# A change to a kernel

A Trainium2 kernel in raw Bass. Each change is traced through the code before it is run; then its result is given, and at the end why.

## The inputs

From the reference program:

~~~python
kernel_name = 'mk_gnn_ffn_d2_gnn_r8_e9f0b8'
~~~

The reference program's inputs, by name, type and shape:

~~~text
x: float32 [6250, 256]
src: int32 [100000]
dst: int32 [100000]
edge_weight: float32 [100000]
L0_gnn_W1: float32 [256, 256]
L0_gnn_al1: float32 [2, 128]
L0_gnn_ar1: float32 [2, 128]
L0_gnn_b1: float32 [2, 128]
L0_gnn_W2: float32 [256, 256]
L0_gnn_al2: float32 [1, 256]
L0_gnn_ar2: float32 [1, 256]
L0_gnn_b2: float32 [1, 256]
L0_ffn_Wg: float32 [256, 8]
L0_ffn_bg: float32 [8]
L0_ffn_W1: float32 [8, 256, 512]
L0_ffn_b1: float32 [8, 512]
L0_ffn_W2: float32 [8, 512, 256]
L0_ffn_b2: float32 [8, 256]
L1_gnn_W1: float32 [256, 256]
L1_gnn_b1: float32 [256]
L1_gnn_W2: float32 [256, 256]
L1_gnn_b2: float32 [256]
L1_gnn_gamma: float32 [256]
L1_gnn_beta: float32 [256]
L1_ffn_Wr: float32 [256, 8]
L1_ffn_br: float32 [8]
L1_ffn_W1: float32 [8, 256, 512]
L1_ffn_b1: float32 [8, 512]
L1_ffn_W2: float32 [8, 512, 256]
L1_ffn_b2: float32 [8, 256]
L1_ffn_gamma: float32 [256]
L1_ffn_beta: float32 [256]
~~~

## The kernel

This version passes the check below. Parts that the changes do not touch are left out, as marked.

~~~python
import concourse.bass as bass
from concourse import mybir
from contextlib import ExitStack
F32 = mybir.dt.float32
BF16 = mybir.dt.bfloat16
I32 = mybir.dt.int32
I16 = mybir.dt.int16
ALU = mybir.AluOpType
ACT = mybir.ActivationFunctionType
AX = mybir.AxisListType
N, D, E = 6250, 256, 100000
HALVES = D // 128
TILE, GROUP_TILES, WIN = 128, 8, 80
GE = TILE * GROUP_TILES
GROUPS = -(-E // GE)
EP = GROUPS * GE
TILES = EP // TILE
NT, CT = 112, 4
CH = NT * CT
CHUNKS = -(-N // CH)
NP = CHUNKS * CH
NA = NP + WIN
PAD_DST = N
UNROLL = 8
PAIR_TILES = 2 * GROUP_TILES
MAX_STEPS = GROUPS + -(-NP // WIN)
LOOPS = (GROUPS - 2) // UNROLL
LONG_LOOPS = -(-(MAX_STEPS - 2) // UNROLL)
# ... lines 29 to 41 left out
BIG = 1.0e30
EXPERTS, HID = 8, 512
HC = HID // 128
# ... lines 45 to 55 stand in the diff
        self.nc, self.name, self.ctx, self.sems = nc, name, ExitStack(), []
    def __enter__(self):
        return self
# ... lines 59 to 64 left out
    def sb(self, name, shape, dt=F32):
        return self.ctx.enter_context(self.nc.sbuf_tensor(f"{self.name}_{name}", shape, dt))
    def ps(self, name, shape, dt=F32):
        return self.ctx.enter_context(self.nc.psum_tensor(f"{self.name}_ps_{name}", shape, dt))
    def sem(self, name):
        self.sems.append(self.nc.alloc_semaphore(f"{self.name}_s_{name}"))
        return self.sems[-1]
    def block(self):
        return self.ctx.enter_context(self.nc.Block())
def make_identity(nc, pool, ident, sem):
    pool.memset(ident[:, :], 0.0).then_inc(sem, 1)
    pool.wait_ge(sem, 1)
    pool.affine_select(out=ident[:, :], in_=ident[:, :], compare_op=ALU.not_equal, fill=1.0, base=0,
                       pattern=[[-1, 128]], channel_multiplier=1).then_inc(sem, 1)
def plan_steps(nc, io, keep, dram):
    with Phase(nc, "plan") as ph:
        per = GROUP_TILES
# ... lines 82 to 87 left out
        last = ph.sb("last", [128, GROUPS], I32)
# ... lines 89 to 120 left out
        loaded, cols_in, iotas, made, stored, tabs, nils, agg_clear = (
            ph.sem(n) for n in ("loaded", "cols_in", "iotas", "made", "stored", "tabs", "nils", "agg_clear"))
        idsem = ph.sem("idsem")
        block = ph.block()
# ... lines 125 to 151 left out
        def _(act):
            act.wait_ge(nils, 1)
            pieces = [(r, min(r + 1280, NODE_ROWS)) for r in range(0, NODE_ROWS, 1280)]
            for lo, hi in pieces:
                act.dma_start(dram["agg"][lo:hi, :].rearrange("(p r) w -> p (r w)", p=128),
                              nil[:, 0:(hi - lo) // 128 * AGG_W]).then_inc(agg_clear, 16)
            for t, w in ((dram["h2"], D + 1), (dram["x2"], D)):
                act.dma_start(t[NP:NODE_ROWS, :].rearrange("(p r) w -> p (r w)", p=128), nil[:, 0:LEAD * w]).then_inc(agg_clear, 16)
            act.wait_ge(agg_clear, 16 * (len(pieces) + 2))
# ... lines 161 to 287 left out
class SecondRows:
# ... lines 289 to 353 left out
    def turn(self, pe, v, k):
# ... lines 355 to 380 left out
    def scale(self, dve, v, k, turn):
        dve.wait_ge(self.agg_in[k], turn * 16 + 16)
        heads_of = self.a[k][:, :].rearrange("p (h w) -> p h w", w=HEAD_W)
        dve.tensor_scalar(self.inv[:, :], heads_of[:, :, HEAD_W - 1], 1e-30, None, ALU.max)
        dve.drain()
        dve.reciprocal(self.inv[:, :], self.inv[:, :])
        dve.drain()
        dve.wait_ge(self.turned2, v + 1)
        for hf in range(HALVES):
            dve.tensor_scalar(self.h[k][:, hf * 128:(hf + 1) * 128], heads_of[:, hf, 0:128], self.inv[:, hf:hf + 1], None, ALU.mult)
        dve.drain().then_inc(self.h_ready2, 1)
    def split(self, dve, v, k):
# ... lines 393 to 405 left out
def edge_walk(nc, keep, dram, name, table, heads, nodes=None):
    H, gat = max(heads, 1), heads > 0
    HW = D // H + 1
    HS = HW + 2 if gat else HW
# ... lines 410 to 414 left out
    with Phase(nc, name) as ph:
        Z = [ph.sb(f"rows{k}", [128, PT, RW]) for k in range(UNROLL // 2)]
        idx = [ph.sb(f"idx{k}", [128, GROUP_TILES], I32) for k in range(UNROLL)]
# ... lines 418 to 421 left out
        S = [ph.sb(f"whot{k}", [128, H, GROUP_TILES, WIN]) for k in range(HOTS)]
# ... lines 423 to 428 left out
        if gat:
# ... lines 430 to 456 left out
            X, L = ph.sb("x", [128, 2, H, CT1]), ph.sb("l", [128, 2, H, CT1])
            LOADS = 16 * (2 + 2 + 2 + 2)
            inputs = [ph.sem(f"inputs{k}") for k in range(INS)]
            (cols4, el_turned, ends_ready, ends_turned, ins_ready, ins_turned, max_ready, x_ready, w_ready,
             sp_tick, row_tick) = (ph.sem(n) for n in (
                 "cols4", "el_turned", "ends_ready", "ends_turned", "ins_ready", "ins_turned", "max_ready",
                 "x_ready", "w_ready", "sp_tick", "row_tick"))
        gathered = [ph.sem(f"gathered{k}") for k in range(UNROLL)]
# ... lines 465 to 472 stand in the diff
        AHEAD = 2
        def row_of(eng, v):
            return eng.value_load(keep["seqtab"][0:1, bass.ds(v, 1)], min_val=0, max_val=NODE_ROWS - TILE)
        def pairs_left(eng):
            return eng.value_load(keep["tail"][0:1, 1:2], min_val=LEAST_TAIL // 2, max_val=NODE_TILES // 2)
        def turns(eng):
            return eng.value_load(keep["n0tab"][0:1, STEP_TAB:STEP_TAB + 1], min_val=LOOPS, max_val=LONG_LOOPS)
# ... lines 480 to 483 left out
        if gat:
            @block.sync
            def _(sp):
                def load(p, q):
                    sp.wait_ge(cols4, p + 1)
                    sp.sem_inc(sp_tick, 1)
                    for j in range(2):
# ... lines 491 to 494 left out
                        sp.dma_start(erw[q][:, j, :], er_rows[bass.ds(n0, WIN), :]).then_inc(inputs[q], 16)
                        sp.dma_start(R[q][j * GROUP_TILES * H:(j + 1) * GROUP_TILES * H, :],
                                     dram[f"reset{H}"][bass.ds(g * (GROUP_TILES * H), GROUP_TILES * H), :]) \
                          .then_inc(inputs[q], 16)
# ... lines 499 to 512 stand in the diff
                if node:
                    node.start_sp(sp)
# ... lines 515 to 523 left out
                if node:
# ... lines 525 to 528 left out
                    with sp.Fori(0, left) as i:
# ... lines 530 to 532 left out
                        node.store(sp, i * 2 + (u + 1), 0, row_of(sp, i * 2 + (u + 1)))
                    node.store(sp, left * 2 + u, 1, row_of(sp, left * 2 + u))
                    node.finish_sp(sp, [left + (n * (PAIRS // 2) + 1)] * 2)
# ... lines 536 to 548 stand in the diff
                pool.sem_inc(pool_tick, 1)
                for t in range(GROUP_TILES):
                    pool.indirect_dma_start(
                        out=Z[k // 2][:, k % 2 * GROUP_TILES + t, :], out_offset=None, in_=table,
                        in_offset=bass.IndirectOffsetOnAxis(ap=idx[k][:, t:t + 1], axis=0)).then_inc(gathered[k], 16)
# ... lines 554 to 560 left out
        def _(act):
            def copy_idx(s, k):
                g = group(act, s)
                act.activation(idx[k][:, :], keep["src"][:, bass.ds(g * GROUP_TILES, GROUP_TILES)],
                               ACT.Copy).then_inc(idx_ready, 1)
# ... lines 566 to 573 left out
            def exps(p, q):
# ... lines 575 to 577 left out
                act.activation(W[q][:, :, :], Dd[:, :, :], ACT.Exp, scale=-1.0).then_inc(w_ready, 1)
                act.wait_ge(w_ready, p + 1)
                act.sem_inc(act_tick, 1)
            def scale(s, k, w):
                act.wait_ge(hot0_ready, s + 1)
                act.wait_ge(done8, s + (UNROLL + 1 - HOTS))
                for t in range(GROUP_TILES):
                    col = k % 2 * GROUP_TILES + t
                    last = act.activation(S[k % HOTS][:, H - 1, t, :], S0[k % HOTS][:, t, :], ACT.Copy,
                                          scale=w[:, H - 1, col:col + 1] if gat else weight[k][:, t:t + 1])
                last.then_inc(scaled_ready, 1)
            def window(s, k, started):
# ... lines 590 to 593 left out
                act.activation(wsb[k % 2][:, :], P[k % 2][0:WIN, 0:AW], ACT.Copy).then_inc(win_ready2, 1)
                act.wait_ge(win_ready2, s + 3)
                act.dma_start(agg[bass.ds(n0, WIN), 0:AW], wsb[k % 2][:, :]).then_inc(stored, 16)
# ... lines 597 to 599 left out
            act.wait_ge(consts, 1)
# ... lines 601 to 883 left out
def layer_norm_stats(dve, x, stats, mv):
    for t in range(CT):
        dve.bn_stats(stats[:, t, :], x[:, t, :])
    dve.drain()
    for t in range(CT):
        dve.bn_aggr(mv[:, t, :], stats[:, t, :])
    dve.drain()
    dve.tensor_scalar(mv[:, :, 1:2], mv[:, :, 1:2], LN_EPS, None, ALU.add)
def normalise(dve, out, x, mv, rstd):
    dve.reciprocal(rstd[:, :], mv[:, :, 1])
    dve.drain()
    for t in range(CT):
        dve.tensor_scalar(out[:, t, :], x[:, t, :], mv[:, t, 0:1], rstd[:, t:t + 1], ALU.subtract, ALU.mult)
# ... lines 897 to 908 left out
def chunk_rows(ap, c):
    return ap[bass.ds(c * CH, CH), :].rearrange("(t p) w -> p t w", p=NT)
def attention_rows(nc, io, keep, dram):
    H = 2
    HW = D // H + 1
    HS, AW = HW + 2, D + 2 * H
# ... lines 915 to 929 left out
        stats = ph.sb("stats", [NT, CT, 6])
        mv = ph.sb("mv", [NT, CT, 2])
        rstd = ph.sb("rstd", [NT, CT])
# ... lines 933 to 937 left out
        w_in, augmented, var_ready, std_ready, h_used2, tr_ready = (sems[n] for n in (
            "w_in", "augmented", "var_ready", "std_ready", "h_used2", "tr_ready"))
        tr_used1, hT_ready, z_tiles8, z_copied4, er_done = (sems[n] for n in (
            "tr_used1", "hT_ready", "z_tiles8", "z_copied4", "er_done"))
        h_ready, ones_set, stored2, zeros, tick, ptick = (sems[n] for n in (
            "h_ready", "ones_set", "stored2", "zeros", "tick", "ptick"))
        x_in, store = (sems["x_in0"], sems["x_in1"]), (sems["store0"], sems["store1"])
        block = ph.block()
        TURNS = CHUNKS // 2
# ... lines 947 to 1058 left out
def after_attention(nc, io, keep, dram):
    ident = keep["ident"]
    with Phase(nc, "post") as ph:
# ... lines 1062 to 1065 left out
        before = ph.sb("before", [NT, EXPERTS, EXPERTS])
# ... lines 1067 to 1069 left out
        x1 = [ph.sb(f"x1{k}", [NT, CT, D]) for k in range(2)]
        h = [ph.sb(f"h{k}", [NT, CT, D]) for k in range(2)]
        stats, mv, rstd = ph.sb("stats", [NT, CT, 6]), ph.sb("mv", [NT, CT, 2]), ph.sb("rstd", [NT, CT])
# ... lines 1073 to 1083 left out
        x_in, agg_in, store = (x_in0, x_in1), (agg_in0, agg_in1), (store0, store1)
        block = ph.block()
        TURNS = CHUNKS // 2
# ... lines 1087 to 1115 left out
        def _(act):
            act.wait_ge(w_in, 64)
            def std(c, k, used):
                act.wait_ge(var_ready, c + 1)
                act.activation(mv[:, :, 1:2], mv[:, :, 1:2], ACT.Sqrt).then_inc(std_ready, 1)
                act.wait_ge(tr_ready, c + 1)
                for hf in range(HALVES):
                    last = act.activation(hT[:, hf, :], psT[hf][:, 0:CH], ACT.Copy)
                last.then_inc(hT_ready, 1)
            pipeline(act, (std, 1))
        @block.tensor
        def _(pe):
            pe.wait_ge(w_in, 64)
            def gate(c, k, used):
                pe.wait_ge(hT_ready, c + 1)
# ... lines 1131 to 1140 left out
        def _(dve):
            dve.wait_ge(w_in, 64)
            def residual(c, k, used):
                dve.wait_ge(agg_in[k], used * 16 + 16)
# ... lines 1145 to 1149 left out
                dve.wait_ge(stored2, c + 1)
# ... lines 1151 to 1156 left out
                dve.drain().then_inc(var_ready, 1)
                dve.wait_ge(std_ready, c + 1)
# ... lines 1159 to 1181 left out
def dispatch(nc, io, keep, dram):
    TT = CHUNKS * CT
    with Phase(nc, "disp") as ph:
# ... lines 1185 to 1187 left out
        within = ph.sb("within", [NT, TT, EXPERTS])
        tot = ph.sb("tot", [NT, EXPERTS, TT])
        run = ph.sb("run", [NT, EXPERTS, TT])
        flat1 = ph.sb("flat1", [NT, EXPERTS * TT])
        cnt, cnti = ph.sb("cnt", [NT, EXPERTS]), ph.sb("cnti", [NT, EXPERTS], I32)
        blk, blki = ph.sb("blk", [NT, EXPERTS]), ph.sb("blki", [NT, EXPERTS], I32)
# ... lines 1194 to 1220 stand in the diff
            sp.dma_start(keep["blktab"][:, 0:MAX_BLOCKS], dram["blk"]).then_inc(tab, 16)
            sp.wait_ge(tab, 32)
# ... lines 1223 to 1250 stand in the diff
            pe.wait_ge(iot, 2)
# ... lines 1252 to 1257 stand in the diff
            dve.memset(flat1[:, :], 1.0)
# ... lines 1259 to 1264 stand in the diff
            dve.drain()
            dve.tensor_tensor_scan(run[:, :, :].rearrange("p e t -> p (e t)"), flat1[:, :],
                                   tot[:, :, :].rearrange("p e t -> p (e t)"), 0.0, ALU.mult, ALU.add)
# ... lines 1268 to 1292 left out
            dve.tensor_copy(keep["blktab"][:, MAX_BLOCKS:MAX_BLOCKS + 1], nbh[:, :])
            dve.tensor_scalar(keep["blktab"][:, MAX_BLOCKS + 1:MAX_BLOCKS + 2], nbh[:, :], 1.0, None, ALU.subtract)
# ... lines 1295 to 1297 left out
            dve.tensor_scalar(hi[:, :, :], pos[:, :, :], -float(SLOTS), None, ALU.add)
            dve.drain()
# ... lines 1300 to 1317 stand in the diff
    with Phase(nc, "exp") as ph:
        W1 = [ph.sb(f"w1{k}", [128, HALVES, HID]) for k in range(2)]
# ... lines 1320 to 1324 left out
        g = [ph.sb(f"g{k}", [128, HC, BLOCK]) for k in range(2)]
        y = [ph.sb(f"y{k}", [128, BT, D]) for k in range(2)]
# ... lines 1327 to 1335 stand in the diff
        pair = ph.sem("pair")
        block = ph.block()
        LOADS = 4 * 16
        def turns(eng):
            return eng.value_load(keep["blktab"][0:1, MAX_BLOCKS:MAX_BLOCKS + 1], min_val=1, max_val=MAX_BLOCKS // 2)
        def all_but_one(eng):
            return eng.value_load(keep["blktab"][0:1, MAX_BLOCKS + 1:MAX_BLOCKS + 2], min_val=1,
                                  max_val=MAX_BLOCKS // 2 - 1)
        def ahead(eng, front, back):
            m = all_but_one(eng)
            front(0, 0, 0)
            with eng.Fori(0, m) as i:
                back(i * 2, 0, i, lambda: front(i * 2 + 1, 1, i))
                back(i * 2 + 1, 1, i, lambda: front(i * 2 + 2, 0, i + 1))
            back(m * 2, 0, m, lambda: front(m * 2 + 1, 1, m))
# ... lines 1351 to 1362 stand in the diff
                sp.sem_inc(tick, 1)
                for to, ap in ((W1, io["ffn_W1"][one, :, :].rearrange("o (k p) n -> p (o k) n", p=128)),
                               (W2, io["ffn_W2"][one, :, :].rearrange("o (k p) n -> p (o k) n", p=128)),
                               (b1, io["ffn_b1"][one, :, :].rearrange("o p k -> (o p) k")),
# ... lines 1367 to 1386 stand in the diff
                for k in range(2):
                    b = i * 2 + k
                    for hc in range(HC):
                        act.wait_ge(hid_done, b * HC + (hc + 1))
                        act.activation(g[k][:, hc, :], psH[hc % 2][:, 0:BLOCK], ACT.Gelu, bias=b1[k][:, hc:hc + 1]) \
                           .then_inc(g_ready, 1)
        @block.tensor
# ... lines 1394 to 1400 stand in the diff
                                            h[k][:, t, hf * 128:(hf + 1) * 128], ident[:, :])
                last.then_inc(tr_done, 1)
            def products(b, k, turn, next_transposes):
                def down(hc):
                    pe.wait_ge(g_ready, b * HC + (hc + 1))
# ... lines 1406 to 1409 left out
                pe.wait_ge(ins[k], turn * LOADS + LOADS)
                pe.wait_ge(hT_ready, b + 1)
                for hc in range(HC):
# ... lines 1413 to 1415 left out
                    last.then_inc(hid_done, 1)
# ... lines 1417 to 1421 left out
                down(HC - 1).then_inc(y_done, 1)
            ahead(pe, transposes, products)
# ... lines 1424 to 1439 stand in the diff
                dve.wait_ge(y_ready, b + 1)
                dve.sem_inc(psy_used2, 1)
                dve.sem_inc(block_used2, 1)
            ahead(dve, copy, rows)
def combine(nc, io, keep, dram):
    with Phase(nc, "comb") as ph:
        x1 = [ph.sb(f"x1{k}", [NT, CT, D]) for k in range(2)]
        ya = [ph.sb(f"ya{k}", [NT, 2, CT, D]) for k in range(2)]
# ... lines 1448 to 1519 stand in the diff
    ident, acc, agg, table = keep["ident"], keep["acc"], dram["agg"], dram["h2"]
    with Phase(nc, "walk3") as ph:
        Z = [ph.sb(f"rows{k}", [128, PT, HW]) for k in range(PAIRS)]
        idx = [ph.sb(f"idx{k}", [128, GROUP_TILES], I32) for k in range(UNROLL)]
# ... lines 1524 to 1526 left out
        S = [ph.sb(f"whot{k}", [128, GROUP_TILES, WIN]) for k in range(HOTS)]
# ... lines 1528 to 1532 left out
        gathered = [ph.sem(f"gathered{k}") for k in range(UNROLL)]
        (idx_ready, local_ready, hot0_ready, hot_ready, scaled_ready, done8, win_ready2, stored, consts, pool_tick,
         act_tick, pe_tick, dve_tick, sp_tick) = (ph.sem(n) for n in (
# ... lines 1536 to 1544 left out
        h2, x2, x3, h3 = ([ph.sb(f"n_{n}{k}", [TILE, D]) for k in range(2)] for n in ("h2_", "x2_", "x3_", "h3_"))
# ... lines 1546 to 1550 left out
        y_ready1, beta_rows = ph.sem("n_y_ready1"), ph.sem("n_beta_rows")
        stats = ph.sb("n_stats", [TILE, 6])
        mv1, mv2 = ph.sb("n_mv1", [TILE, 2]), [ph.sb(f"n_mv2{k}", [TILE, 2]) for k in range(2)]
        rstd, rstd3, shift = (ph.sb("n_" + n, [TILE, 1]) for n in ("rstd", "rstd3", "shift"))
        psA, psH, psRX, psT = (ph.ps("n_" + n, [128, 512]) for n in ("mean", "hid", "rows", "t"))
        psR, psX = psRX[:, 0:D], psRX[:, D:2 * D]
        agg_in, rows_in, x_landed, h_landed = ([ph.sem(f"n_{n}{k}") for k in range(2)]
                                               for n in ("agg_in", "rows_in", "x_landed", "h_landed"))
        (w_in, mean_ready2, mean_turned1, meanT_ready1, hid_done1, g_ready1, msg_done2, var1, std1, x3_ready2, var2,
         std2, norm_ready, h3_ready2, turned2, acc_done1) = (ph.sem("n_" + n) for n in (
             "w_in", "mean_ready2", "mean_turned1", "meanT_ready1", "hid_done1", "g_ready1", "msg_done2", "var1",
             "std1", "x3_ready2", "var2", "std2", "norm_ready", "h3_ready2", "turned2", "acc_done1"))
        block = ph.block()
        def row_of(eng, v):
            return eng.value_load(keep["seqtab"][0:1, bass.ds(v, 1)], min_val=0, max_val=NODE_ROWS - TILE)
        def turns(eng):
            return (eng.value_load(keep["n0tab"][0:1, STEP_TAB:STEP_TAB + 1], min_val=LOOPS, max_val=LONG_LOOPS),
                    eng.value_load(keep["n0tab"][0:1, STEP_TAB + 1:STEP_TAB + 2], min_val=LOOPS - 1,
                                   max_val=LONG_LOOPS - 1))
# ... lines 1570 to 1594 left out
        def _(sp):
# ... lines 1596 to 1605 left out
            def nodes(base, half, c, on):
                k = c % 2
                if on[0]:
                    row = bass.ds(row_of(sp, base + c), TILE)
# ... lines 1610 to 1616 left out
                if on[2]:
                    row = bass.ds(row_of(sp, base + (c - 2)), TILE)
# ... lines 1619 to 1621 left out
                if on[3]:
                    row = bass.ds(row_of(sp, base + (c - 3)), TILE)
# ... lines 1624 to 1626 left out
            def pair(base, half, c, turn, on, ahead):
# ... lines 1628 to 1642 left out
            def gather(s, k):
                pool.wait_ge(done8, s + 1)
                pool.wait_ge(idx_ready, s + 1)
                pool.sem_inc(pool_tick, 1)
                for t in range(GROUP_TILES):
                    pool.indirect_dma_start(
                        out=Z[k // 2][:, k % 2 * GROUP_TILES + t, :], out_offset=None, in_=table,
                        in_offset=bass.IndirectOffsetOnAxis(ap=idx[k][:, t:t + 1], axis=0)).then_inc(gathered[k], 16)
# ... lines 1651 to 1667 left out
            def scale(s, k):
                act.wait_ge(hot0_ready, s + 1)
                act.wait_ge(done8, s + (UNROLL + 1 - HOTS))
                for t in range(GROUP_TILES):
                    last = act.activation(S[k % HOTS][:, t, :], S0[k % HOTS][:, t, :], ACT.Copy,
                                          scale=weight[k][:, t:t + 1])
                last.then_inc(scaled_ready, 1)
# ... lines 1675 to 1929 left out
        before = ph.sb("before", [1, EXPERTS, EXPERTS])
        iot = ph.sb("iota", [1, EXPERTS])
# ... lines 1932 to 1938 left out
        ps = ph.ps("lg", [128, 512])
        w_in, mean_ready, logits, e_in, e_out, w2, bc = (ph.sem(n) for n in (
            "w_in", "mean_ready", "logits", "e_in", "e_out", "w2", "bc"))
        block = ph.block()
        @block.sync
        def _(sp):
            for t, a in ((Wr[:, :, :], io["Wr"].rearrange("(k p) n -> p k n", p=128)), (br[:, :], io["br"]),
                         (before[:, :, :], io["before"][0:1]), (iot[:, :], io["iota8"])):
                sp.dma_start(t, a).then_inc(w_in, 16)
            sp.wait_ge(w_in, 64)
        @block.tensor
        def _(pe):
            pe.wait_ge(w_in, 64)
            pe.wait_ge(mean_ready, 1)
            for hf in range(HALVES):
                last = pe.matmul(ps[0:1, 0:EXPERTS], mean[:, hf:hf + 1], Wr[:, hf, :], start=hf == 0, stop=hf == 1)
            last.then_inc(logits, 1)
            pe.wait_ge(w2, 1)
            pe.matmul(ps[:, 64:66], ones[:, :], tw[:, :], start=True, stop=True).then_inc(bc, 1)
        @block.scalar
        def _(act):
            for n in range(3):
                act.wait_ge(e_in, n + 1)
                w = EXPERTS if n < 2 else 2
                act.activation((ex if n < 2 else tw)[:, 0:w], (sc if n < 2 else tw)[:, 0:w], ACT.Exp).then_inc(e_out, 1)
# ... lines 1964 to 2022 left out
def batch_ffn(nc, io, keep, dram, out):
    acc = keep["acc"]
    FT = 4
# ... lines 2026 to 2028 left out
    with Phase(nc, "ffn") as ph:
# ... lines 2030 to 2041 left out
        stats, mv, rstd = ph.sb("stats", [128, FT, 6]), ph.sb("mv", [128, FT, 2]), ph.sb("rstd", [128, FT])
# ... lines 2043 to 2048 left out
        rows_in, store = (rows_in0, rows_in1), (store0, store1)
        block = ph.block()
# ... lines 2051 to 2120 left out
        def _(pe):
            pe.sem_inc(g_used2, 2)
            pe.wait_ge(scaled, 1)
            def up(c, u, tiles):
# ... lines 2125 to 2128 left out
                last.then_inc(hid_done, 1)
            def down(c, u, tiles):
                q, hc = divmod(u, HC)
                pe.wait_ge(g_ready, c * UNITS + (u + 1))
# ... lines 2133 to 2146 left out
        def _(dve):
# ... lines 2148 to 2156 left out
            def finish(c, k, used, tiles):
                wide = [128, tiles, D]
# ... lines 2159 to 2170 left out
                dve.drain().then_inc(var_ready, 1)
                dve.wait_ge(std_ready, c + 1)
# ... lines 2173 to 2176 left out
                dve.wait_ge(stored2, c + 1)
# ... lines 2178 to 2184 left out
def program(nc, io, out):
    def scratch(name, shape, dt=F32):
        return nc.dram_tensor(name, shape, dt).ap()
    dram = {
        "n0": scratch("step_n0", [1, STEP_TAB], I32), "g": scratch("step_group", [1, STEP_TAB], I32),
        "n0f": scratch("step_n0f", [1, STEP_TAB]), "reset1": scratch("seg_reset", [TILES, TILE + 1]), "reset2": scratch("seg_reset_twice", [2 * TILES, TILE + 1]), "rr": scratch("tile_reset", [GROUPS, 4 * GROUP_TILES]),
        "dst16": scratch("dst16", [GROUPS, GE], I16),
        "z2": scratch("z_two_heads", [NP, AGG_W + 4]), "er2": scratch("er_two_heads", [NA, 6], BF16),
# ... lines 2193 to 2199 stand in the diff
    with Phase(nc, "keep") as kp:
        keep = {
            "ident": kp.sb("ident", [128, 128]), "src": kp.sb("src", [128, TILES], I32),
            "ew": kp.sb("ew", [128, TILES]), "dst": kp.sb("dst", [128, TILES]),
            "winx": kp.sb("winx", [128, WIN]), "n0tab": kp.sb("n0tab", [1, STEP_TAB + 2], I32),
            "gtab": kp.sb("gtab", [1, STEP_TAB], I32), "minus_n0B": kp.sb("minus_n0B", [128, STEP_TAB]),
# ... lines 2206 to 2212 stand in the diff
            "rows1": lambda: attention_rows(nc, io, keep, dram),
            "walk1": lambda: edge_walk(nc, keep, dram, "walk1", dram["z2"], 2, lambda ph: SecondRows(ph, io, keep, dram)),
# ... lines 2215 to 2238 left out
    before = np.tril(np.ones((EXPERTS, EXPERTS), np.float32), -1)
# ... lines 2240 to 2274 left out
~~~

## The check

Each version is built for the chip and then run in the instruction-level simulator with its race detector on. The run must end, and the outputs must be finite and agree with the reference within bounds. A version can fail by a data race, a semaphore race, a deadlock, NaN or inf, wrong values, a read of memory that it has not written, or a refusal by the build. The simulator fills memory that was never written with NaN and refuses most reads of bytes that still belong to an earlier tile.

## Change 1, to the kernel above

~~~diff
--- before.py
+++ after.py
@@ -45,11 +45,8 @@
 LN_EPS = 1e-5
 BLOCK = 256
 MAX_BLOCKS = (2 * NP + EXPERTS * (BLOCK - 1)) // BLOCK
-LEAST_BLOCKS = 2 * NP // BLOCK
 SLOTS = MAX_BLOCKS * BLOCK
-TAIL_ROWS = (SLOTS - LEAST_BLOCKS * BLOCK) // 128
-CLEAR_ROWS = 2 * -(-SLOTS // (2 * GROUPS))
-SLOTS_CLEARED = (LONG_LOOPS * UNROLL + 6) * CLEAR_ROWS
+SLOT_COLS = SLOTS // 128
 CAPACITY = float(-(-N * 5 // (4 * EXPERTS)))
 class Phase:
     def __init__(self, nc, name):
@@ -465,8 +462,6 @@
         (idx_ready, local_ready, hot0_ready, hot_ready, scaled_ready, done8, win_ready2, stored, consts, pool_tick, act_tick, pe_tick, dve_tick) = (
             ph.sem(n) for n in ("idx_ready", "local_ready", "hot0_ready", "hot_ready", "scaled_ready", "done8", "win_ready2", "stored", "consts",
                                 "pool_tick", "act_tick", "pe_tick", "dve_tick"))
-        if name == "walk1":
-            clear, cleared, filled = ph.sb("clear", [128, TAIL_ROWS * D]), ph.sem("cleared"), ph.sem("filled")
         node = nodes(ph) if nodes else None
         block = ph.block()
         PAIRS = UNROLL // 2
@@ -499,14 +494,6 @@
                         sp.dma_start(rr[q][:, :, :, j, :],
                                      dram["rr"][one, :].rearrange("o (c h t) -> o c h t", c=2, h=2)[:, :, 0:H, :]) \
                           .then_inc(inputs[q], 16)
-                        if name == "walk1":
-                            sp.dma_start(dram["hs"][bass.ds((p * 2 + j) * CLEAR_ROWS, CLEAR_ROWS), :]
-                                         .rearrange("(p r) w -> p (r w)", r=2),
-                                         clear[0:CLEAR_ROWS // 2, 0:2 * D]).then_inc(filled, 16)
-                if name == "walk1":
-                    sp.wait_ge(cleared, 1)
-                    sp.dma_start(dram["ys"][LEAST_BLOCKS * BLOCK:SLOTS, :].rearrange("(p r) w -> p (r w)", p=128),
-                                 clear[:, 0:TAIL_ROWS * D]).then_inc(filled, 16)
                 n = turns(sp)
                 for p in range(AHEAD + 1):
                     load(p, p)
@@ -536,13 +523,8 @@
                 for p in range(AHEAD):
                     sp.wait_ge(inputs[(1 + p) % INS], n * LOADS + LOADS)
                 sp.sem_inc(sp_tick, 1)
-                if name == "walk1":
-                    sp.wait_ge(filled, n * (16 * UNROLL) + (48 + 32 * AHEAD))
-                    sp.sem_inc(sp_tick, 1)
         @block.gpsimd
         def _(pool):
-            if name == "walk1":
-                pool.memset(clear[:, :], 0.0).then_inc(cleared, 1)
             def gather(s, k):
                 pool.wait_ge(done8, s + 1)
                 pool.wait_ge(idx_ready, s + 1)
@@ -1194,27 +1176,25 @@
         upto, bend, off = (ph.sb(n, [NT, EXPERTS]) for n in ("upto", "bend", "off"))
         pos = ph.sb("pos", [NT, TT, EXPERTS])
         hi = ph.sb("hi", [NT, TT, EXPERTS])
-        slot = ph.sb("slot", [NT, 2, TT])
+        slot, sloti = ph.sb("slot", [NT, TT, 2]), ph.sb("sloti", [NT, TT, 2], I32)
+        col, coli, row = ph.sb("col", [NT, TT, 2]), ph.sb("coli", [NT, TT, 2], I32), ph.sb("row", [NT, TT, 2])
+        tok, toki = ph.sb("tok", [NT, TT, 2]), ph.sb("toki", [NT, TT, 2], I32)
+        line, linei = ph.sb("line", [NT, 128]), ph.sb("linei", [NT, 128], I32)
+        trash, trashi = ph.sb("trash", [128, SLOT_COLS + 4]), ph.sb("trashi", [128, SLOT_COLS + 4], I32)
+        PER = 2 * CT
+        is_row = [ph.sb(f"is_row{k}", [NT, PER, 128]) for k in range(2)]
+        is_col = [ph.sb(f"is_col{k}", [NT, PER, SLOT_COLS]) for k in range(2)]
+        who, second, pad = (ph.sb(n, [128, SLOT_COLS]) for n in ("who", "second", "pad"))
         lane, lanef = ph.sb("lane", [NT, 1], I32), ph.sb("lanef", [NT, 1])
         ecmp, ecnt, ecnti = ph.sb("ecmp", [NT, EXPERTS]), ph.sb("ecnt", [NT, 1]), ph.sb("ecnti", [NT, 1], I32)
         nbi, nbh = ph.sb("nbi", [1, 1], I32), ph.sb("nbh", [1, 1], I32)
-        rows = [ph.sb(f"rows{k}", [NT, CT, D]) for k in range(2)]
-        idx = [ph.sb(f"idx{k}", [NT, 2 * CT], I32) for k in range(2)]
-        psW, psS = ph.ps("within", [NT, 512]), ph.ps("tot", [NT, 512])
-        names = "tri_in counted slots rows_in0 rows_in1 scattered0 scattered1 idx_ready sent2 tick tab iot ptick".split()
-        (tri_in, counted, slots, rows_in0, rows_in1, scattered0, scattered1, idx_ready, sent2, tick, tab, iot,
-         ptick) = (ph.sem(n) for n in names)
-        rows_in, scattered = (rows_in0, rows_in1), (scattered0, scattered1)
+        psW, psS, psL = ph.ps("within", [NT, 512]), ph.ps("tot", [NT, 512]), ph.ps("list", [128, 512])
+        names = "tri_in counted slots made listed2 tab iot consts tick".split()
+        tri_in, counted, slots, made, listed2, tab, iot, consts, tick = (ph.sem(n) for n in names)
         block = ph.block()
-        TURNS = CHUNKS // 2
         @block.sync
         def _(sp):
             sp.dma_start(tri[:, :], io["upper"]).then_inc(tri_in, 16)
-            with sp.Fori(0, TURNS) as i:
-                for k in range(2):
-                    sp.wait_ge(sent2, i * 2 + (k + 1))
-                    sp.sem_inc(tick, 1)
-                    sp.dma_start(rows[k][:, :, :], chunk_rows(dram["h"], i * 2 + k)).then_inc(rows_in[k], 16)
             sp.wait_ge(slots, 1)
             sp.dma_start(dram["blk"].rearrange("o (p c) -> (o p) c", c=1), ecnti[0:MAX_BLOCKS, :]).then_inc(tab, 16)
             sp.wait_ge(tab, 16)
@@ -1223,28 +1203,10 @@
         @block.gpsimd
         def _(pool):
             pool.iota(lane[:, :], pattern=[[0, 1]], base=0, channel_multiplier=1).then_inc(iot, 1)
-            pool.wait_ge(slots, 1)
-            with pool.Fori(0, TURNS) as i:
-                for k in range(2):
-                    pool.wait_ge(rows_in[k], i * 16 + 16)
-                    pool.wait_ge(idx_ready, i * 2 + (k + 1))
-                    pool.sem_inc(ptick, 1)
-                    for q in range(2):
-                        for t in range(CT):
-                            pool.indirect_dma_start(
-                                out=dram["hs"], out_offset=bass.IndirectOffsetOnAxis(
-                                    ap=idx[k][:, q * CT + t:q * CT + t + 1], axis=0),
-                                in_=rows[k][:, t, :], in_offset=None, bounds_check=SLOTS - 1, oob_is_err=False) \
-                                .then_inc(scattered[k], 16)
-            for k in range(2):
-                pool.wait_ge(scattered[k], 16 * 2 * CT * TURNS)
-        @block.scalar
-        def _(act):
-            act.sem_inc(sent2, 2)
-            with act.Fori(0, TURNS) as i:
-                for k in range(2):
-                    act.wait_ge(scattered[k], i * (16 * 2 * CT) + 16 * 2 * CT)
-                    act.sem_inc(sent2, 1)
+            pool.iota(toki[:, :, :], pattern=[[NT, TT], [NP, 2]], base=1, channel_multiplier=1)
+            pool.iota(linei[:, :], pattern=[[1, 128]], base=0, channel_multiplier=0)
+            pool.iota(trashi[:, :], pattern=[[128, SLOT_COLS + 4]], base=2 * NP + 1, channel_multiplier=1)
+            pool.drain().then_inc(consts, 1)
         @block.tensor
         def _(pe):
             pe.wait_ge(tri_in, 16)
@@ -1252,6 +1214,12 @@
             flat = mask[:, :, :].rearrange("p t e -> p (t e)")
             pe.matmul(psW[:, 0:TT * EXPERTS], tri[:, :], flat, start=True, stop=True)
             pe.matmul(psS[:, 0:TT * EXPERTS], ones[:, :], flat, start=True, stop=True).then_inc(counted, 1)
+            for c in range(CHUNKS):
+                pe.wait_ge(made, c + 1)
+                for u in range(PER):
+                    last = pe.matmul(psL[:, 0:SLOT_COLS], is_row[c % 2][:, u, :], is_col[c % 2][:, u, :],
+                                     start=c == 0 and u == 0, stop=c == CHUNKS - 1 and u == PER - 1)
+                last.then_inc(listed2, 1)
         @block.vector
         def _(dve):
             dve.memset(ones[:, :], 1.0)
@@ -1259,6 +1227,11 @@
             dve.drain().then_inc(iot, 1)
             dve.wait_ge(iot, 2)
             dve.tensor_copy(lanef[:, :], lane[:, :])
+            dve.wait_ge(consts, 1)
+            dve.tensor_copy(tok[:, :, :], toki[:, :, :])
+            dve.tensor_copy(line[:, :], linei[:, :])
+            dve.tensor_copy(trash[:, :], trashi[:, :])
+            dve.memset(keep["rows_of"][:, SLOT_COLS:SLOT_COLS + 4], 0.0)
             dve.wait_ge(counted, 1)
             dve.tensor_copy(tot[:, :, :], psS[:, 0:TT * EXPERTS].rearrange("p (t e) -> p e t", e=EXPERTS))
             dve.tensor_copy(within[:, :, :], psW[:, 0:TT * EXPERTS].rearrange("p (t e) -> p t e", e=EXPERTS))
@@ -1300,18 +1273,47 @@
             dve.tensor_tensor(pos[:, :, :], pos[:, :, :], mask[:, :, :], ALU.mult)
             dve.tensor_tensor(hi[:, :, :], hi[:, :, :], mask[:, :, :], ALU.mult)
             dve.drain()
-            dve.tensor_reduce(slot[:, 0, :], pos[:, :, :], axis=AX.X, op=ALU.max)
-            dve.tensor_reduce(slot[:, 1, :], hi[:, :, :], axis=AX.X, op=ALU.min)
-            dve.drain()
-            dve.tensor_scalar(slot[:, 1, :], slot[:, 1, :], float(SLOTS), None, ALU.add)
-            dve.drain()
-            dve.tensor_copy(keep["slot"][:, :, :], slot[:, :, :])
+            dve.tensor_reduce(slot[:, :, 0], pos[:, :, :], axis=AX.X, op=ALU.max)
+            dve.tensor_reduce(slot[:, :, 1], hi[:, :, :], axis=AX.X, op=ALU.min)
             dve.drain().then_inc(slots, 1)
-            with dve.Fori(0, TURNS) as i:
-                for k in range(2):
-                    dve.wait_ge(sent2, i * 2 + (k + 1))
-                    dve.tensor_copy(idx[k][:, :].rearrange("p (q t) -> p q t", q=2),
-                                    keep["slot"][:, :, bass.ds((i * 2 + k) * CT, CT)]).then_inc(idx_ready, 1)
+            dve.tensor_scalar(slot[:, :, 1], slot[:, :, 1], float(SLOTS), None, ALU.add)
+            dve.drain()
+            dve.tensor_copy(sloti[:, :, :], slot[:, :, :])
+            dve.drain()
+            dve.tensor_scalar(coli[:, :, :], sloti[:, :, :], 7, None, ALU.arith_shift_right)
+            dve.drain()
+            dve.tensor_copy(col[:, :, :], coli[:, :, :])
+            dve.drain()
+            dve.scalar_tensor_tensor(row[:, :, :], col[:, :, :], -128.0, slot[:, :, :], ALU.mult, ALU.add)
+            dve.drain()
+            for c in range(CHUNKS):
+                if c >= 2:
+                    dve.wait_ge(listed2, c - 1)
+                wide = [NT, PER, 128]
+                dve.tensor_tensor(is_row[c % 2][:, :, :], line[:, :].unsqueeze(1).to_broadcast(wide),
+                                  row[:, c * CT:(c + 1) * CT, :].rearrange("p t q -> p (t q)").unsqueeze(2).to_broadcast(wide),
+                                  ALU.is_equal)
+                for u in range(PER):
+                    t, q = c * CT + u // 2, u % 2
+                    last = dve.tensor_scalar(is_col[c % 2][:, u, :], line[:, 0:SLOT_COLS], col[:, t, q:q + 1], tok[:, t, q:q + 1],
+                                             ALU.is_equal, ALU.mult)
+                last.then_inc(made, 1)
+            dve.wait_ge(listed2, CHUNKS)
+            dve.tensor_copy(who[:, :], psL[:, 0:SLOT_COLS])
+            dve.drain()
+            dve.scalar_tensor_tensor(pad[:, :], who[:, :], 0.5, trash[:, 0:SLOT_COLS], ALU.is_lt, ALU.mult)
+            dve.tensor_scalar(second[:, :], who[:, :], NP + 0.5, float(NP), ALU.is_gt, ALU.mult)
+            dve.tensor_scalar(who[:, :], who[:, :], 1.0, None, ALU.subtract)
+            dve.drain()
+            dve.tensor_tensor(pad[:, :], pad[:, :], who[:, :], ALU.add)
+            dve.tensor_tensor(second[:, :], who[:, :], second[:, :], ALU.subtract)
+            dve.drain()
+            dve.tensor_copy(keep["home"][:, 0:SLOT_COLS], pad[:, :])
+            dve.tensor_scalar(keep["home"][:, SLOT_COLS:SLOT_COLS + 4], trash[:, SLOT_COLS:SLOT_COLS + 4], 1.0, None, ALU.subtract)
+            dve.tensor_scalar(second[:, :], second[:, :], 0.0, None, ALU.max)
+            dve.drain()
+            dve.tensor_copy(keep["rows_of"][:, 0:SLOT_COLS], second[:, :])
+            dve.drain()
 def experts(nc, io, keep, dram):
     ident = keep["ident"]
     BT = BLOCK // 128
@@ -1327,9 +1329,11 @@
         psT = ph.ps("t", [128, 512])
         psH = [ph.ps(f"hid{k}", [128, 512]) for k in range(2)]
         psY = [[ph.ps(f"y{k}{t}", [128, 512]) for t in range(BT)] for k in range(2)]
-        names = ("in0 in1 tr_done hT_ready hid_done g_ready y_done y_ready store0 store1 stored2 block_used2 "
+        idx = [ph.sb(f"idx{k}", [128, BT], I32) for k in range(2)]
+        home = [ph.sb(f"home{k}", [128, BT], I32) for k in range(2)]
+        names = ("in0 in1 tr_done hT_ready hid_done g_ready y_done y_ready store0 store1 block_used2 "
                  "psy_used2 tick").split()
-        (in0, in1, tr_done, hT_ready, hid_done, g_ready, y_done, y_ready, store0, store1, stored2, block_used2,
+        (in0, in1, tr_done, hT_ready, hid_done, g_ready, y_done, y_ready, store0, store1, block_used2,
          psy_used2, tick) = (ph.sem(n) for n in names)
         ins, store = (in0, in1), (store0, store1)
         rows_in, h_used2 = [ph.sem(f"rows_in{k}") for k in range(2)], ph.sem("h_used2")
@@ -1351,12 +1355,7 @@
             back(m * 2 + 1, 1, m, lambda: None)
         @block.sync
         def _(sp):
-            def load_rows(b, k, turn):
-                sp.wait_ge(h_used2, b + 1)
-                sp.sem_inc(tick, 1)
-                sp.dma_start(h[k][:, :, :], dram["hs"][bass.ds(b * BLOCK, BLOCK), :]
-                             .rearrange("(t p) w -> p t w", p=128)).then_inc(rows_in[k], 16)
-            def load_weights(b, k, turn, next_rows):
+            def load_weights(b, k):
                 e = sp.value_load(keep["blktab"][0:1, bass.ds(b, 1)], min_val=0, max_val=EXPERTS - 1)
                 one = bass.ds(e, 1)
                 sp.wait_ge(block_used2, b + 1)
@@ -1367,20 +1366,37 @@
                                (b2, io["ffn_b2"][one, :].to_broadcast([128, D]))):
                     t = to[k]
                     sp.dma_start(t[:, :, :] if len(t.shape) == 3 else t[:, :], ap).then_inc(ins[k], 16)
-                next_rows()
-            ahead(sp, load_rows, load_weights)
+            with sp.Fori(0, turns(sp)) as i:
+                for k in range(2):
+                    load_weights(i * 2 + k, k)
         @block.gpsimd
         def _(pool):
-            pool.sem_inc(stored2, 2)
-            with pool.Fori(0, turns(pool)) as i:
-                for k in range(2):
-                    b = i * 2 + k
-                    pool.wait_ge(y_ready, b + 1)
-                    pool.sem_inc(pair, 1)
-                    pool.dma_start(dram["ys"][bass.ds(b * BLOCK, BLOCK), :].rearrange("(t p) w -> p t w", p=128),
-                                   y[k][:, :, :]).then_inc(store[k], 16)
-                    pool.wait_ge(store[k], i * 16 + 16)
-                    pool.sem_inc(stored2, 1)
+            def gather(b, k, turn):
+                pool.wait_ge(h_used2, b + 1)
+                pool.sem_inc(pair, 1)
+                for t in range(BT):
+                    pool.indirect_dma_start(
+                        out=h[k][:, t, :], out_offset=None, in_=dram["h"],
+                        in_offset=bass.IndirectOffsetOnAxis(ap=idx[k][:, t:t + 1], axis=0)).then_inc(rows_in[k], 16)
+            def scatter(b, k, turn, next_gather):
+                next_gather()
+                pool.wait_ge(y_ready, b + 1)
+                pool.sem_inc(pair, 1)
+                for t in range(BT):
+                    pool.indirect_dma_start(
+                        out=dram["ys"], out_offset=bass.IndirectOffsetOnAxis(ap=home[k][:, t:t + 1], axis=0),
+                        in_=y[k][:, t, :], in_offset=None).then_inc(store[k], 16)
+            pool.wait_ge(h_used2, 2)
+            for k in range(2):
+                for t in range(BT):
+                    pool.indirect_dma_start(
+                        out=dram["ys"], out_offset=bass.IndirectOffsetOnAxis(ap=home[k][:, t:t + 1], axis=0),
+                        in_=y[k][:, t, :], in_offset=None).then_inc(store[k], 16)
+            ahead(pool, gather, scatter)
+            m = all_but_one(pool)
+            for k in range(2):
+                pool.wait_ge(store[k], m * (16 * BT) + 2 * 16 * BT)
+                pool.sem_inc(pair, 1)
         @block.scalar
         def _(act):
             with act.Fori(0, turns(act)) as i:
@@ -1394,7 +1410,7 @@
         def _(pe):
             pe.sem_inc(block_used2, 2)
             def transposes(b, k, turn):
-                pe.wait_ge(rows_in[k], turn * 16 + 16)
+                pe.wait_ge(rows_in[k], turn * (16 * BT) + 16 * BT)
                 for hf in range(HALVES):
                     for t in range(BT):
                         last = pe.transpose(psT[:, hf * BLOCK + t * 128:hf * BLOCK + (t + 1) * 128],
@@ -1424,16 +1440,21 @@
         @block.vector
         def _(dve):
             dve.sem_inc(psy_used2, 2)
-            dve.sem_inc(h_used2, 2)
+            for k in range(2):
+                dve.tensor_copy(idx[k][:, :], keep["rows_of"][:, k * BT:(k + 1) * BT])
+                dve.tensor_copy(home[k][:, :], keep["home"][:, SLOT_COLS + k * BT:SLOT_COLS + (k + 1) * BT])
+                dve.memset(y[k][:, :, :], 0.0)
+            dve.drain().then_inc(h_used2, 2)
             def copy(b, k, turn):
                 dve.wait_ge(tr_done, b + 1)
                 dve.tensor_copy(hT[k][:, :, :], psT[:, :].rearrange("p (h n) -> p h n", h=HALVES)) \
                    .then_inc(hT_ready, 1)
-                dve.sem_inc(h_used2, 1)
+                dve.tensor_copy(idx[k][:, :], keep["rows_of"][:, bass.ds((b + 2) * BT, BT)]).then_inc(h_used2, 1)
             def rows(b, k, turn, next_copy):
                 next_copy()
                 dve.wait_ge(y_done, b + 1)
-                dve.wait_ge(stored2, b + 1)
+                dve.wait_ge(store[k], turn * (16 * BT) + 16 * BT)
+                dve.tensor_copy(home[k][:, :], keep["home"][:, bass.ds(b * BT, BT)])
                 for t in range(BT):
                     last = dve.tensor_tensor(y[k][:, t, :], psY[k][t][:, 0:D], b2[k][:, :], ALU.add)
                 last.then_inc(y_ready, 1)
@@ -1448,72 +1469,73 @@
         x2 = [ph.sb(f"x2{k}", [NT, CT, D]) for k in range(2)]
         h2 = [ph.sb(f"h2{k}", [NT, CT, D + 1]) for k in range(2)]
         y = ph.sb("y", [NT, CT, D])
-        idx = [ph.sb(f"idx{k}", [NT, 2 * CT], I32) for k in range(2)]
-        stats, mv, rstd = ph.sb("stats", [NT, CT, 6]), ph.sb("mv", [NT, CT, 2]), ph.sb("rstd", [NT, CT])
-        names = ("x1_in0 x1_in1 y_in0 y_in1 idx_ready used2 var_ready std_ready h2_ready store0 store1 stored2 tick "
-                 "ptick atick").split()
-        (x1_in0, x1_in1, y_in0, y_in1, idx_ready, used2, var_ready, std_ready, h2_ready, store0, store1, stored2,
-         tick, ptick, atick) = (ph.sem(n) for n in names)
-        x1_in, y_in, store = (x1_in0, x1_in1), (y_in0, y_in1), (store0, store1)
+        stats, rstd = ph.sb("stats", [NT, CT, 6]), ph.sb("rstd", [NT, CT])
+        mv = [ph.sb(f"mv{k}", [NT, CT, 2]) for k in range(2)]
+        names = ("x1_in0 x1_in1 y_in0 y_in1 used2 x2_ready var_ready std_ready h2_ready x2_store0 x2_store1 h2_store0 "
+                 "h2_store1 tick ptick atick").split()
+        (x1_in0, x1_in1, y_in0, y_in1, used2, x2_ready, var_ready, std_ready, h2_ready, x2_store0, x2_store1, h2_store0,
+         h2_store1, tick, ptick, atick) = (ph.sem(n) for n in names)
+        x1_in, y_in, x2_store, h2_store = (x1_in0, x1_in1), (y_in0, y_in1), (x2_store0, x2_store1), (h2_store0, h2_store1)
         block = ph.block()
         TURNS = CHUNKS // 2
         @block.sync
         def _(sp):
-            sp.sem_inc(stored2, 2)
-            with sp.Fori(0, TURNS) as i:
-                for k in range(2):
-                    sp.wait_ge(h2_ready, i * 2 + (k + 1))
-                    sp.sem_inc(tick, 1)
-                    sp.dma_start(chunk_rows(dram["x2"], i * 2 + k), x2[k][:, :, :]).then_inc(store[k], 16)
-                    sp.dma_start(chunk_rows(dram["h2"], i * 2 + k), h2[k][:, :, :]).then_inc(store[k], 16)
-                    sp.wait_ge(store[k], i * 32 + 32)
-                    sp.sem_inc(stored2, 1)
+            for k in range(2):
+                sp.sem_inc(x2_store[k], 16)
+                sp.sem_inc(h2_store[k], 16)
+            def put_x2(c, k, used):
+                sp.wait_ge(x2_ready, c + 1)
+                sp.sem_inc(tick, 1)
+                sp.dma_start(chunk_rows(dram["x2"], c), x2[k][:, :, :]).then_inc(x2_store[k], 16)
+            def put_h2(c, k, used):
+                sp.wait_ge(h2_ready, c + 1)
+                sp.sem_inc(tick, 1)
+                sp.dma_start(chunk_rows(dram["h2"], c), h2[k][:, :, :]).then_inc(h2_store[k], 16)
+            pipeline(sp, (put_x2, 1), (put_h2, 0))
+            for k in range(2):
+                sp.wait_ge(x2_store[k], 16 * TURNS + 16)
+                sp.wait_ge(h2_store[k], 16 * TURNS + 16)
         @block.gpsimd
         def _(pool):
             with pool.Fori(0, TURNS) as i:
                 for k in range(2):
-                    pool.wait_ge(used2, i * 2 + (k + 1))
-                    pool.wait_ge(idx_ready, i * 2 + (k + 1))
+                    c = i * 2 + k
+                    pool.wait_ge(used2, c + 1)
                     pool.sem_inc(ptick, 1)
                     for q in range(2):
-                        for t in range(CT):
-                            pool.indirect_dma_start(
-                                out=ya[k][:, q, t, :], out_offset=None, in_=dram["ys"],
-                                in_offset=bass.IndirectOffsetOnAxis(ap=idx[k][:, q * CT + t:q * CT + t + 1], axis=0),
-                                bounds_check=SLOTS - 1, oob_is_err=False).then_inc(y_in[k], 16)
+                        pool.dma_start(ya[k][:, q, :, :], chunk_rows(dram["ys"][q * NP:(q + 1) * NP, :], c)).then_inc(y_in[k], 16)
         @block.scalar
         def _(act):
             def load(c, k, used):
                 act.wait_ge(used2, c + 1)
                 act.sem_inc(atick, 1)
                 act.dma_start(x1[k][:, :, :], chunk_rows(dram["x1"], c)).then_inc(x1_in[k], 16)
-                act.activation(idx[k][:, :].rearrange("p (q t) -> p q t", q=2),
-                               keep["slot"][:, :, bass.ds(c * CT, CT)], ACT.Copy).then_inc(idx_ready, 1)
             def std(c, k, used):
                 act.wait_ge(var_ready, c + 1)
-                act.activation(mv[:, :, 1:2], mv[:, :, 1:2], ACT.Sqrt).then_inc(std_ready, 1)
+                act.activation(mv[k][:, :, 1:2], mv[k][:, :, 1:2], ACT.Sqrt).then_inc(std_ready, 1)
             pipeline(act, (load, 1), (std, 0))
         @block.vector
         def _(dve):
             dve.sem_inc(used2, 2)
             for k in range(2):
                 dve.memset(h2[k][:, :, D:D + 1], 1.0)
-            with dve.Fori(0, TURNS) as i:
-                for k in range(2):
-                    c = i * 2 + k
-                    dve.wait_ge(x1_in[k], i * 16 + 16)
-                    dve.wait_ge(y_in[k], i * (16 * 2 * CT) + 16 * 2 * CT)
-                    dve.wait_ge(stored2, c + 1)
-                    dve.tensor_tensor(y[:, :, :], ya[k][:, 0, :, :], ya[k][:, 1, :, :], ALU.add)
-                    dve.drain()
-                    dve.tensor_tensor(x2[k][:, :, :], y[:, :, :], x1[k][:, :, :], ALU.add)
-                    dve.drain()
-                    dve.sem_inc(used2, 1)
-                    layer_norm_stats(dve, x2[k], stats, mv)
-                    dve.drain().then_inc(var_ready, 1)
-                    dve.wait_ge(std_ready, c + 1)
-                    normalise(dve, h2[k][:, :, 0:D], x2[k], mv, rstd)
-                    dve.drain().then_inc(h2_ready, 1)
+            def add(c, k, used):
+                dve.wait_ge(y_in[k], used * 32 + 32)
+                dve.tensor_tensor(y[:, :, :], ya[k][:, 0, :, :], ya[k][:, 1, :, :], ALU.add)
+                dve.drain()
+                dve.wait_ge(x1_in[k], used * 16 + 16)
+                dve.wait_ge(x2_store[k], used * 16 + 16)
+                dve.tensor_tensor(x2[k][:, :, :], y[:, :, :], x1[k][:, :, :], ALU.add)
+                dve.drain().then_inc(x2_ready, 1)
+                dve.sem_inc(used2, 1)
+                layer_norm_stats(dve, x2[k], stats, mv[k])
+                dve.drain().then_inc(var_ready, 1)
+            def scale(c, k, used):
+                dve.wait_ge(std_ready, c + 1)
+                dve.wait_ge(h2_store[k], used * 16 + 16)
+                normalise(dve, h2[k][:, :, 0:D], x2[k], mv[k], rstd)
+                dve.drain().then_inc(h2_ready, 1)
+            pipeline(dve, (add, 1), (scale, 0))
 def mean_walk(nc, io, keep, dram):
     HW, PT = D + 1, PAIR_TILES
     PAIRS, HOTS, LOCAL_AHEAD = UNROLL // 2, 4, 4
@@ -2193,7 +2215,7 @@
         "z1": scratch("z_one_head", [NODE_ROWS, D + 3]), "er1": scratch("er_one_head", [NODE_ROWS, 3], BF16),
         "agg": scratch("agg", [NODE_ROWS + WIN, AGG_W]),
         "x1": scratch("x1", [NP, D]), "x2": scratch("x2", [NODE_ROWS, D]), "h2": scratch("h2", [NODE_ROWS, D + 1]),
-        "h": scratch("h", [NP, D]), "hs": scratch("h_slots", [SLOTS_CLEARED, D]), "ys": scratch("y_slots", [SLOTS, D]),
+        "h": scratch("h", [NP, D]), "ys": scratch("y_tokens", [2 * NP + SLOTS + 512, D]),
         "blk": scratch("block_expert", [1, MAX_BLOCKS], I32),
         "x3": scratch("x3", [NODE_ROWS, D]), "h3": scratch("h3", [NODE_ROWS, D]),
     }
@@ -2206,7 +2228,8 @@
             "nodeB": kp.sb("nodeB", [128, STEP_TAB]), "carry": kp.sb("carry", [128, STEP_TAB]),
             "seqtab": kp.sb("seqtab", [1, MAX_UNITS], I32), "tail": kp.sb("tail", [1, 2], I32), "expert": kp.sb("expert", [1, 2], I32),
             "expert_w": kp.sb("expert_w", [128, 2]), "mask": kp.sb("mask", [NT, CHUNKS * CT, EXPERTS]),
-            "slot": kp.sb("slot", [NT, 2, CHUNKS * CT], I32), "blktab": kp.sb("blktab", [1, MAX_BLOCKS + 2], I32),
+            "rows_of": kp.sb("rows_of", [128, SLOT_COLS + 4], I32), "home": kp.sb("home", [128, SLOT_COLS + 4], I32),
+            "blktab": kp.sb("blktab", [1, MAX_BLOCKS + 2], I32),
         }
         steps = {
             "plan": lambda: plan_steps(nc, io, keep, dram),
~~~

### Trace

1. The hunks in order.
   - Constants: `LEAST_BLOCKS`, `TAIL_ROWS` and the clear sizes go, `SLOT_COLS` comes.
   - Walk1: `clear`, `cleared`, `filled` and their DMAs go (three hunks).
   - Dispatch declarations: one-hot buffers, iotas, PSUM `psL`, semaphores `made`, `listed2`, `consts`. The row loads, scatter and scalar block go.
   - Dispatch pool iotas, PE list matmuls, DVE setup and inversion.
   - Experts: `idx`, `home`; gather from `dram["h"]`, scatter to `dram["ys"]`; `stored2` goes.
   - Combine: plain loads of `ys`, separate x2 and h2 stores, two `mv`, pipelined DVE and SP.
   - `ys` becomes `[2*NP+SLOTS+512, D]`, `hs` goes; `keep["slot"]` becomes `rows_of` and `home`.

2. Sizes. NP is 14*448 = 6272. MAX_BLOCKS is (12544+2040)//256 = 56, so SLOTS is 14336 and SLOT_COLS is 112. `line[:, 0:SLOT_COLS]` fits in 128. `psL[:, 0:112]` takes 448 bytes of its own bank.

3. Removed clearing. Who still needs zeros? `hs` has no reader left. Experts read `dram["h"]`, whose NP rows the old dispatch loaded in full. Combine reads `ys` rows 0..12543 only, so it depends on every one of them being scattered.

4. Token numbers. `toki` is 1 + p + 112*t + 6272*q. A chunk row in `chunk_rows` is c*448 + t*112 + p, and with t running 0..55 this is the same row. The largest value is 12544, exact in fp32.

5. List matmul. For u, t = c*4+u//2 and q = u%2, matching `"p t q -> p (t q)"`. Row one-hots [112,128] are stationary and `is_col` [112,112] moves, so `psL[row, col]` receives the token. `start` is true only at c=0,u=0 and the other matmuls accumulate in that bank. `psW` and `psS` are separate full-bank tensors, so their starts clear other bits and DVE reads there share no bank with `psL`.

6. One-hot reuse. At c=2 DVE waits `listed2` 1, which PE posts after chunk 0; at c=13 it waits 12, after chunk 11. PE waits `made` 1 to 14, incremented by the last `is_col` write, behind `is_row` on the same in-order queue. `dve.wait_ge(listed2, CHUNKS)` precedes the `psL` read. No cycle results.

7. Slot split. `sloti` shifted right by 7 gives the column, and `row = col*-128 + slot` gives 0..127. Every read of a fresh result follows a drain. The shift has int32 input and output, and the cast to `col` is separate. Does `slots` post too early? SP then reads `ecnti`, and the later in-place update touches `slot` only.

8. Inversion. Empty slot: who=0, pad = (2NP+1+slot) + (-1) = 2NP+slot. Filled slot: pad = token-1. `second` subtracts NP when who > 6272.5 and is clamped at 0, so gathers stay in 0..6271. `who` is rewritten in place after two earlier reads, and the sums that use it follow a drain. Dummy columns 112..115 give 2NP+14336 up to 27391; `ys` has 27392 rows. All destinations are unique within and across scatters.

9. Could a token lack a slot, leaving NaN in `ys`? The position arithmetic is unchanged where printed. The old combine gathered into an uncleared `ya` with out-of-bounds indices skipped, so a missing slot would already have exposed unwritten bytes there. The mask lines are left out, but nothing printed gives a missing slot.

10. Experts start. DVE fills `idx`, `home` and zeroes `y`, then its drain adds 2 to `h_used2`. Pool waits 2 and issues the dummy scatters: `store[k]` reaches 32. `rows` at turn 0 waits 32; scatter(0) follows `y_ready` 1, which follows that wait, so the count cannot be filled by a later DMA. At turn 10 it waits 352 = 32 + 10*32. At the end Pool waits m*32+64, the dummy plus m+1 turns.

11. Experts order. Pool: gather 0, gather 1, scatter 0, gather 2, scatter 1. Gather 2 needs `h_used2` 3, from copy(0), after `tr_done` 1. Does transposes(1) starve? Gather 1 is issued before the `y_ready` 1 wait. Transposes(2) may precede products(1), but gather 2 needs only copy(0), and scatter 0 needs y 0, finished earlier. No wait cycle appears.

12. `idx[k]` is rewritten in copy(b) after `tr_done`, which follows `rows_in[k]` at 32 per turn, so both gathers have landed. `home[k]` and `y[k]` are rewritten behind the `store[k]` wait. The largest column read is (55+2)*2+2 = 116, exactly the width, and the last four columns were memset.

13. SP weights run turns = m+1 iterations over two blocks, matching `ahead`. `block_used2` still opens with 2.

14. Combine DVE. Taking `pipeline` (its body is left out) as one ahead: add0, add1, scale0, add2, scale1. Add2 overwrites `x2[0]` and `mv[0]` after scale0 on the same queue and behind its drain. It waits `x2_store[0]` 32: the initial 16 plus put_x2(0), which SP issues before put_h2(0). Scale2 waits `h2_store[0]` 32. ACT: load2 needs `used2` 3, given by add0; std1 follows it. Nothing blocks.

15. `x2_store` and `h2_store` mix an SP `sem_inc` of 16 with DMA increments. The Trainium skill's DMA page says a DMA semaphore must be 0 at first DMA use. Is that a failure here? For counting it is harmless: add(0) waits 16 and the first store needs `x2_ready` 1 after it, so no wait has two possible fillers. These are SP (HWDGE) DMAs, where the same page has the issuing sequencer itself write what is left of the count when fewer than 16 engines run the DMA. On the Pool queue the code uses real dummy scatters instead. Whether the builder objects is not shown, so a residual risk stays.

16. `y_in[k]` gets two DMAs of 16 and the wait is `used*32+32`. The next turn is issued only after `used2` follows the drained adds. Final SP waits are 16*7+16 = 128, correct.

17. Space: dispatch adds about 15 KiB of one-hots and a few small tables, and drops 8 KiB of `rows`. Walk1 shrinks. PSUM in dispatch holds three banks.

18. The forecast is a pass. The riskiest new access is the scatter through `home[k]` into `ys`, closed by `dve.wait_ge(store[k], turn * (16 * BT) + 16 * BT)` and by the unique trash rows. The main remaining doubt is the preset of DMA semaphores in combine, a possible refusal or semaphore complaint.

Verdict before the run: it passes the check (chance of passing: 77 in 100).

### Result

The version passed the check. It also gave the right result on a Trainium2 chip.

## Why change 1 passed

A near version failed with a data race:

~~~text
RaceCondition: Single-core race (core 0)
WRITE(y_tokens) without proper synchronization with prior op WRITE(y_tokens) that updates exp_s_store0 to 16, but this WRITE only waited on exp_s_store0 >= 0 since its last clear or decrement (129 increments before that are not counted). Both are SDMA packets (numbered per (queue, engine) ring, over the whole run, in the order their producers registered them): prior is packet #1611 on SWDGE queue 0 (qPoolDynamic) engine 0; current is packet #1612 on SWDGE queue 0 (qPoolDynamic) engine 0: same ring (engine 0), but no packet from #1611 up to (not including) #1612 carries DMB or WB, and a bit on  [cut]
[cut]
~~~

From that version to this one:

~~~diff
--- before.py
+++ after.py
@@ -1181,5 +1181,5 @@
         tok, toki = ph.sb("tok", [NT, TT, 2]), ph.sb("toki", [NT, TT, 2], I32)
         line, linei = ph.sb("line", [NT, 128]), ph.sb("linei", [NT, 128], I32)
-        trash, trashi = ph.sb("trash", [128, 1]), ph.sb("trashi", [128, 1], I32)
+        trash, trashi = ph.sb("trash", [128, SLOT_COLS + 4]), ph.sb("trashi", [128, SLOT_COLS + 4], I32)
         PER = 2 * CT
         is_row = [ph.sb(f"is_row{k}", [NT, PER, 128]) for k in range(2)]
@@ -1206,5 +1206,5 @@
             pool.iota(toki[:, :, :], pattern=[[NT, TT], [NP, 2]], base=1, channel_multiplier=1)
             pool.iota(linei[:, :], pattern=[[1, 128]], base=0, channel_multiplier=0)
-            pool.iota(trashi[:, :], pattern=[[0, 1]], base=2 * NP + 1, channel_multiplier=1)
+            pool.iota(trashi[:, :], pattern=[[128, SLOT_COLS + 4]], base=2 * NP + 1, channel_multiplier=1)
             pool.drain().then_inc(consts, 1)
         @block.tensor
@@ -1302,5 +1302,5 @@
             dve.tensor_copy(who[:, :], psL[:, 0:SLOT_COLS])
             dve.drain()
-            dve.tensor_scalar(pad[:, :], who[:, :], 0.5, trash[:, 0:1], ALU.is_lt, ALU.mult)
+            dve.scalar_tensor_tensor(pad[:, :], who[:, :], 0.5, trash[:, 0:SLOT_COLS], ALU.is_lt, ALU.mult)
             dve.tensor_scalar(second[:, :], who[:, :], NP + 0.5, float(NP), ALU.is_gt, ALU.mult)
             dve.tensor_scalar(who[:, :], who[:, :], 1.0, None, ALU.subtract)
@@ -1310,6 +1310,5 @@
             dve.drain()
             dve.tensor_copy(keep["home"][:, 0:SLOT_COLS], pad[:, :])
-            for k in range(2):
-                dve.tensor_scalar(keep["home"][:, SLOT_COLS + k:SLOT_COLS + k + 1], trash[:, :], 1.0, None, ALU.subtract)
+            dve.tensor_scalar(keep["home"][:, SLOT_COLS:SLOT_COLS + 4], trash[:, SLOT_COLS:SLOT_COLS + 4], 1.0, None, ALU.subtract)
             dve.tensor_scalar(second[:, :], second[:, :], 0.0, None, ALU.max)
             dve.drain()
@@ -1444,5 +1443,5 @@
             for k in range(2):
                 dve.tensor_copy(idx[k][:, :], keep["rows_of"][:, k * BT:(k + 1) * BT])
-                dve.tensor_copy(home[k][:, :], keep["home"][:, SLOT_COLS:SLOT_COLS + BT])
+                dve.tensor_copy(home[k][:, :], keep["home"][:, SLOT_COLS + k * BT:SLOT_COLS + (k + 1) * BT])
                 dve.memset(y[k][:, :, :], 0.0)
             dve.drain().then_inc(h_used2, 2)
@@ -2217,5 +2216,5 @@
         "agg": scratch("agg", [NODE_ROWS + WIN, AGG_W]),
         "x1": scratch("x1", [NP, D]), "x2": scratch("x2", [NODE_ROWS, D]), "h2": scratch("h2", [NODE_ROWS, D + 1]),
-        "h": scratch("h", [NP, D]), "ys": scratch("y_tokens", [2 * NP + 128, D]),
+        "h": scratch("h", [NP, D]), "ys": scratch("y_tokens", [2 * NP + SLOTS + 512, D]),
         "blk": scratch("block_expert", [1, MAX_BLOCKS], I32),
         "x3": scratch("x3", [NODE_ROWS, D]), "h3": scratch("h3", [NODE_ROWS, D]),
~~~

The easiest place to break is the set of scatters into `dram["ys"]` that run without a wait between them. Before `ahead`, Pool issues four dummy scatters, and each block then issues two more. Within one `store[k]` round nothing orders the two `t` scatters, so their rows must differ.

`pattern=[[128, SLOT_COLS + 4]]` with `channel_multiplier=1` makes `trash` equal 12545 + 128*col + p. An empty slot therefore goes to 12544 + its own slot number. Dummy columns 112 to 115 cover rows 26880 to 27391 of 27392. Real tokens keep rows below 12544.

In the near version `trash` was one column. Every dummy column, and every empty slot of a given partition, named row 12544 + p. Its message reports two writes of `y_tokens`, the prior one taking `exp_s_store0` to 16 and the current one having waited only for 0. These are likely the dummy scatters `t=0` and `t=1` of `k=0`. Sharing a ring did not help.

The deciding rule comes from the message and from the DMA skill page: two DMA writes of the same rows through one engine or queue are not ordered by sharing it, and a completion wait between them orders them. Reuse of `home[k]` and `y[k]` is held by `dve.wait_ge(store[k], turn * (16 * BT) + 16 * BT)`.

The trace in hindsight. The forecast was right. Step 8 decided it: it computed the trash rows and found all destinations unique, which is exactly what the near version lacked.

Step 12 is false in "The largest column read is (55+2)*2+2 = 116": that is the exclusive end of the slice, and the largest column read is 115.

Step 9's "a missing slot would already have exposed unwritten bytes there" does not hold: after the first two chunks, for one, the old `ya[k]` held rows of an earlier chunk, which are written bytes.

Steps 9 and 14 rested on left-out lines: the slot positions and block count, and the body of `pipeline`. The result settles for this check that every combined row was written and that the pipelined order holds. It also settles step 15's doubt for this build and run: adding 16 by `sem_inc` to `x2_store` and `h2_store` before their first DMA was accepted, and the chip run gave the right result.

To carry over. When padding or dummy entries are scattered by several indirect DMAs with no wait between them, compute their destination rows and check that they differ across the DMAs as well as within one; a shared queue or ring does not order the writes.
